# A change to a kernel

A Trainium2 kernel in raw Bass. Each change is traced through the code before it is run; then its result is given, and at the end why.

## The inputs

From the reference program:

~~~python
kernel_name = 'mk_pixart_seq_d1_seqx_r2_338e10'
~~~

The reference program's inputs, by name, type and shape:

~~~text
x: float32 [1, 4096, 512]
ctx_1024: float32 [1, 3202, 512]
cond_1024: float32 [1, 512]
L0_xcond_Wq: float32 [512, 512]
L0_xcond_bq: float32 [512]
L0_xcond_Wkv: float32 [512, 1024]
L0_xcond_bkv: float32 [1024]
L0_xcond_Wp: float32 [512, 512]
L0_xcond_bp: float32 [512]
L0_xcond_Wss_q: float32 [512, 1024]
L0_xcond_bss_q: float32 [1024]
L0_xcond_Wss_kv: float32 [512, 1024]
L0_xcond_bss_kv: float32 [1024]
~~~

## The kernel

This version passes the check below. Parts that the changes do not touch are left out, as marked.

~~~python
from contextlib import ExitStack
import concourse.bass as bass
# ... lines 3 to 9 stand in the diff
AX_X = mybir.AxisListType.X
RMAX = bass.bass_isa.ReduceOp.max
ds = bass.ds
EPS = 1e-5
NH = 16
SHIFT_OK_SUM = 1e25
SHIFT_OK_RECIP = 1e20
def cross_attention(nc, x, ctx, cond, Wq, bq, Wkv, bkv, Wp, bp, Wss_q, bss_q, Wss_kv, bss_kv, out):
    _, LQ, H = x.shape
    LKV = ctx.shape[1]
    DH = H // NH
    FT = H // P
    HG = P // DH
    NG = NH // HG
    QB = 512
    NB = LQ // QB
    TPB = QB // P
    NT = LKV // P
    TAIL = LKV - NT * P
    CT = 5
    NC = NT // CT
    KB = -(-LKV // QB)
    KP = KB * QB
    RING = 3
    PR = 5
    ADDS = NT - 1
    LAST = NG - 1
# ... lines 37 to 48 stand in the diff
    o_dram = nc.dram_tensor("o_sums", [H, LQ], F32).ap()
    l_dram = nc.dram_tensor("l_sums", [NH, LQ], F32).ap()
    r_dram = nc.dram_tensor("l_recip", [NH, LQ], F32).ap()
    START = 64
# ... lines 53 to 61 left out
    def prologue():
        with ExitStack() as st:
            def sb(name, shape, dt=F32):
                return st.enter_context(nc.sbuf_tensor(name, shape, dt))
            def sem(name):
                return st.enter_context(nc.semaphore(name))
            ident = sb("ident", [P, P])
# ... lines 69 to 81 left out
            bq_c = sb("bq_c", [P, FT])
            bk_c = sb("bk_c", [P, FT])
            bv0_b = sb("bv0_b", [P, TPB, P])
            bp_b = sb("bp_b", [P, H])
# ... lines 86 to 93 stand in the diff
            aggr = sb("aggr", [P, TPB, 2])
# ... lines 95 to 97 left out
            bank = st.enter_context(nc.psum_tensor("bank", [P, 8, 512], F32))
            consts = sem("consts")
# ... lines 100 to 107 left out
            ss_cols = sem("ss_cols")
# ... lines 109 to 115 stand in the diff
            sp_carrier = sem("sp_carrier_p")
            stat_step = sem("stat_step")
            h_ready = sem("h_ready")
# ... lines 119 to 132 stand in the diff
                    self.n = 2 * half + off
                    self.par = off % 2
                    self.use = half + off // 2
                    self.splits = NB * FT + (self.n - NB) if kv else self.n * FT
                    self.results = NB * FT + 2 * (self.n - NB) if kv else self.n * FT
                    self.m_tiles = 1 if kv else FT
                def token0(self):
                    return (self.n - NB) * QB if self.kv else self.n * QB
            N_ALL = NB + KB
# ... lines 142 to 157 left out
            with nc.Block() as block:
                @block.sync
                def _(sp):
# ... lines 161 to 167 left out
                    for w, weight in enumerate((Wss_q, Wss_kv)):
# ... lines 169 to 171 left out
                        if w == 0:
                            sp.dma_start(bp_b[:, :], bp.rearrange("(a n) -> a n", a=1)
                                         .broadcast_to([P, H])).then_inc(bp_in, 16)
                        first_load(w)
                    for b in blocks(sp):
                        cols = ds(b.token0(), QB)
                        if b.kv:
# ... lines 179 to 196 stand in the diff
                @block.gpsimd
                def _(pool):
                    raise_to_start(pool, from_start)
                    nc.gpsimd.memset(ident[:, :], 0.0).then_inc(consts, 1)
# ... lines 201 to 229 left out
                def _(pe):
# ... lines 231 to 258 left out
                    for b in blocks(pe):
                        if ahead(b, 1):
                            transposes(ahead(b, 1))
# ... lines 262 to 274 stand in the diff
                                                      start=(k == 0), stop=(k == FT - 1))
                            mm.then_inc(proj_done, 1)
                            for j in range(TPB):
                                for k in range(FT):
                                    mm = nc.tensor.matmul(bank[:, 5 + 2 * b.par, j * P:(j + 1) * P],
# ... lines 280 to 283 left out
                def _(act):
# ... lines 285 to 317 left out
                    for b in blocks(act):
                        if ahead(b, 1):
# ... lines 320 to 332 stand in the diff
                    nc.vector.tensor_scalar_add(silu_d[:, :], silu_e[:, :], 1.0).then_inc(silu_step, 1)
# ... lines 334 to 381 left out
                    nc.vector.tensor_scalar_add(mod[:, :, 0:FT], cols[:, :, 0:FT], 1.0)
                    nc.vector.tensor_copy(mod[:, :, FT:2 * FT], cols[:, :, FT:2 * FT]).then_inc(mod_ready, 1)
                    scale(Blk(0, 1, False))
                    for b in blocks(dve):
# ... lines 386 to 397 stand in the diff
                            nc.vector.tensor_tensor(vs[:, :, :].rearrange("p j f -> p (j f)"), bank[:, 5 + 2 * b.par, :],
                                                    bv0_b[:, :, :].rearrange("p j f -> p (j f)"),
                                                    ALU.add).then_inc(v_ready, 1)
    def attention_and_check():
        with ExitStack() as st:
            def sb(name, shape, dt=F32):
# ... lines 404 to 414 stand in the diff
            acc2 = sb("acc2", [P, HG, QB])
            o_sb = sb("o_sb", [P, QB])
            l_sb = sb("l_sb", [P, QB])
            ones = sb("ones", [P, DH])
            ones_blk = sb("ones_blk", [TAIL * HG, P])
            zero_bias = sb("zero_bias", [P, 1])
            s_max = sb("s_max", [P, 1])
# ... lines 422 to 427 left out
            W5 = H * 4
            work = sb("work", [P, 5 * W5])
            xt = work[:, 0:W5].rearrange("p (t q) -> p t q", t=FT)
            wk = work[:, W5:W5 + H].rearrange("p (t n) -> p t n", t=FT)
# ... lines 432 to 448 stand in the diff
            ring = st.enter_context(nc.psum_tensor("ring", [P, 2 * RING, 512], F32))
            o_ps = st.enter_context(nc.psum_tensor("o_ps", [P, 512], F32))
            l_ps = st.enter_context(nc.psum_tensor("l_ps", [P, 512], F32))
            consts = sem("consts_a")
            fills = sem("fills")
            exact_consts = sem("exact_consts")
            k_in = [sem(f"k_in{c}") for c in range(NC)]
            tail_in = sem("tail_in")
            q_in = [sem(f"q_in{i}") for i in range(2)]
            s_ready = sem("s_ready")
            e_done = sem("e_done")
            sample_ready = sem("sample_ready")
            sample_max = sem("sample_max")
            wait_carrier = sem("wait_carrier_a")
            sp_carrier = sem("sp_carrier")
# ... lines 464 to 470 stand in the diff
            m_rows = sem("m_rows")
# ... lines 472 to 489 left out
            l_taken = sem("l_taken")
            group_max = sem("group_max")
            rows_taken = sem("rows_taken")
# ... lines 493 to 499 stand in the diff
            on_ready = sem("on_ready")
# ... lines 501 to 507 stand in the diff
            AT_Y = (0, 9, 14, 19)
            AT_SAMPLE = 18
            class Unit:
                def __init__(self, G, half, par):
                    self.G, self.par = G, par
                    self.b = 2 * half + par
                    self.u = G * NB + self.b
                    self.use = G * (NB // 2) + half
                    self.starts_group = isinstance(half, int) and half == 0 and par == 0
# ... lines 517 to 520 left out
            def scores_done(U, n):
# ... lines 522 to 550 stand in the diff
                sp.wait_ge(o_taken, START + U.u + 1)
                sp.dma_start(o_dram[ds(g * P, P), ds(U.b * QB, QB)], o_sb[:, :]).then_inc(o_out, 16)
            def store_l(sp, g, U):
                sp.wait_ge(l_taken, START + U.u + 1)
# ... lines 555 to 565 left out
            class Task:
                def __init__(self, g, b):
                    self.g, self.b = g, b
                    self.t = g * KB + b
            def load_xt(sp, T):
                sp.wait_ge(kv_ready, START + 2 * T.t)
                sp.sem_inc(sp_carrier, 1)
                sp.dma_start(xt, xt_dram[:, ds(T.b * QB, QB)].rearrange("(t p) q -> p t q", p=P)).then_inc(xt_in, 16)
# ... lines 574 to 582 stand in the diff
                sp.wait_ge(v_done, START + T.t + 1)
                sp.dma_start(v_dram[cols, rows].rearrange("(j p) f -> p j f", p=P), v_st).then_inc(v_out, 16)
            def load_xy(sp, b, half):
                sp.wait_ge(y_out[half], START + 16 * b)
# ... lines 587 to 613 left out
            def transfers(sp):
                load_q(sp, 0, Unit(0, 0, 0))
                load_keys(sp, 0, 0, [0])
                for g in groups(sp):
# ... lines 618 to 628 left out
                    def unit(U, prev, nxt):
                        load_q(sp, g, nxt)
                        load_xt(sp, Task(g, U.b))
                        store_o(sp, g, prev)
                        store_v(sp, Task(g, prev.b))
                        store_l(sp, g, prev)
                        store_k(sp, Task(g, U.b))
                    with sp.Fori(1, NB // 2) as half:
                        unit(Unit(g, half - 1, 1), Unit(g, half - 1, 0), Unit(g, half, 0))
                        unit(Unit(g, half, 0), Unit(g, half - 1, 1), Unit(g, half, 1))
                    load_q(sp, g + 1, Unit(g + 1, 0, 0))
# ... lines 640 to 646 stand in the diff
                load_tail(sp, LAST, LAST)
# ... lines 648 to 709 left out
            def sample_maxima(pool):
                with pool.Fori(0, NG) as G:
                    pool.wait_ge(sample_max, G + 1)
# ... lines 713 to 749 stand in the diff
                    if t == 0:
                        pe.wait_ge(o_taken, START + U.u)
                    for h in range(HG):
                        cols = slice(h * DH, (h + 1) * DH)
# ... lines 754 to 760 left out
                def denominators(U, steps=(0, 1)):
                    for step in steps:
# ... lines 763 to 768 left out
                        else:
                            nc.tensor.matmul(l_ps[:, :], ones_blk[:, :], pt_tail[U.par][:, :], start=False, stop=True,
# ... lines 771 to 795 stand in the diff
                        pe.wait_ge(task_w_in, TASK_W * (T.g + 1))
                        pe.wait_ge(xt_in, 16 * (T.t + 1))
                        pe.wait_ge(l_taken, START + T.g * NB + T.b)
                    if half in (0, 1):
                        cols = slice(half * QB // 2, (half + 1) * QB // 2)
                        mm = nc.tensor.matmul(l_ps[:, cols], wk[:, k, :], xt[:, k, cols],
                                              start=(k == 0), stop=(k == FT - 1))
# ... lines 803 to 809 stand in the diff
                            mm = nc.tensor.matmul(l_ps[:, j * P:(j + 1) * P], xt[:, k, j * P:(j + 1) * P], wv[:, k, :],
                                                  start=(k == 0), stop=(k == FT - 1))
                            if i == FT * TPB - 1:
                                mm.then_inc(kv_ready, 1)
                def output_step(b, j, g, bank):
                    if g == 0:
                        if b == 0 and j == 0:
                            pe.wait_ge(wp_in, 16)
                        pe.wait_ge(on_ready, START + b + 1)
                    divided = o_in if b == NB - 1 else on
                    mm = nc.tensor.matmul(bank, divided[:, g, j * P:(j + 1) * P], wp[:, g, :],
                                          start=(g == 0), stop=(g == NG - 1))
# ... lines 822 to 852 stand in the diff
                    with pe.Fori(0, NG) as g:
                        with pe.Fori(0, NB // 2) as half:
# ... lines 855 to 868 stand in the diff
                            denominators(Unit(g - 1, NB // 2 - 1, 1), [t - AT_L])
                        project(Task(g, 0), t)
# ... lines 871 to 878 left out
                    def last_side(t):
                        if t == AT_L:
# ... lines 881 to 888 stand in the diff
                        unit(U[1], U[2], side_of(U[1], U[0]))
                        unit(U[2], U[3], side_of(U[2], U[1]))
                    unit(Unit(g, NB // 2 - 1, 1), Unit(g + 1, 0, 0), last_side)
# ... lines 892 to 917 left out
            def act_run(act, exact):
# ... lines 919 to 927 left out
                def unit(U, side):
                    for t in range(NT):
                        act.wait_ge(pv_done, START + NT * U.u + t - PR + 1)
                        if t < PR:
                            act.wait_ge(p_added, START + ADDS * (U.u - 1) + add_of(t + NT - PR))
                        else:
                            act.wait_ge(p_added, START + ADDS * U.u + add_of(t - PR))
                        for pair in range(2):
                            n = 2 * t + pair
                            act.wait_ge(s_ready, scores_done(U, n))
                            bank = 2 * (n % RING)
                            nc.scalar.activation(pt[t % PR][:, 2 * pair:2 * pair + 2, :], ring[:, bank:bank + 2, :],
                                                 ACT.Exp, scale=SCALE, bias=bias[:, :]).then_inc(e_done, 1)
                        side(t)
                    act.wait_ge(s_ready, scores_done(U, ITEMS - 1))
                    rows = TAIL * HG
                    nc.scalar.activation(pt_tail[U.par][:, :], ring[0:rows, 2 * ((ITEMS - 1) % RING), :],
                                         ACT.Exp, scale=SCALE, bias=bias[0:rows, :]).then_inc(e_done, 1)
                def new_shift(G):
                    if not (isinstance(G, int) and G == 0):
                        act.wait_ge(e_done, G * NB * ITEMS)
# ... lines 949 to 958 stand in the diff
                            for par in range(2):
                                U = Unit(g + NG, half, par)
                                unit(U, lambda t: None)
# ... lines 962 to 964 left out
                def side_of(prev, T, at_l=AT_L + 3):
                    def side(t):
                        if prev is not None and t == 0:
                            take_o(prev)
# ... lines 969 to 975 stand in the diff
                    before = None if isinstance(g, int) else Unit(g - 1, NB // 2 - 1, 1)
                    unit(Unit(g, 0, 0), side_of(before, Task(g, 0)))
# ... lines 978 to 989 left out
            def dve_run(dve, exact):
                def unit(U, side):
                    sums = (acc[U.par], acc2)
                    for t in [1] + list(range(3, NT)):
                        k = add_of(t)
                        dve.wait_ge(e_done, scores_done(U, 2 * t + 1))
                        if k == 1:
                            dve.wait_ge(l_ready, START + U.u - 1)
                        elif k == 2:
                            dve.wait_ge(p_added, START + ADDS * U.u)
                        else:
                            dve.wait_ge(p_added, START + ADDS * U.u + k - 2)
                        a = sums[(k - 1) % 2]
                        nc.vector.tensor_tensor(a[:, :, :], (pt[t - 1] if k <= 2 else a)[:, :, :], pt[t % PR][:, :, :],
                                                ALU.add).then_inc(p_added, 1)
                        side(t)
# ... lines 1006 to 1019 stand in the diff
                    nc.vector.tensor_tensor(v_st, l_ps[:, :].rearrange("p (j n) -> p j n", j=TPB), bv_b,
                                            ALU.add).then_inc(v_done, 1)
# ... lines 1022 to 1042 left out
                def row_maxima(v):
                    for hs in range(HG * TPB):
                        for part in range(3):
                            dve.wait_ge(rows_ready, 3 * (HG * TPB * v + hs) + part + 1)
                            src = o_ps[:, 0:P + TAIL] if part == 2 else \
                                ring[:, 3 * part:3 * part + 3, :].rearrange("p b n -> p (b n)")
                            nc.vector.reduce_max(m_part[:, hs, part:part + 1], src, AX_X).then_inc(rows_taken, 1)
                    dve.wait_ge(rows_taken, START + 3 * HG * TPB * (v + 1))
# ... lines 1051 to 1057 stand in the diff
                            for par in range(2):
                                U = Unit(g + NG, half, par)
# ... lines 1060 to 1082 stand in the diff
                            for j, at in enumerate(AT_Y):
                                if t == at + NG - 1:
                                    add_y(b - 2, j, l_ps[:, :])
# ... lines 1086 to 1116 left out
            with nc.Block() as block:
# ... lines 1118 to 1124 left out
                        store_reciprocals(sp)
# ... lines 1126 to 1132 stand in the diff
                    pool.wait_ge(consts, 3)
                    nc.gpsimd.affine_select(out=blk, in_=blk, compare_op=ALU.is_ge, fill=0.0, base=0,
                                            pattern=[[-TAIL, HG], [0, DH]], channel_multiplier=1).then_inc(consts, 1)
                    pool.wait_ge(consts, 4)
                    nc.gpsimd.affine_select(out=blk, in_=blk, compare_op=ALU.is_ge, fill=0.0, base=TAIL - 1,
# ... lines 1138 to 1149 stand in the diff
                @block.tensor
                def _(pe):
                    pe.wait_ge(consts, 5)
# ... lines 1153 to 1175 left out
    def exact_epilogue():
        with ExitStack() as st:
            def sb(name, shape, dt=F32):
                return st.enter_context(nc.sbuf_tensor(name, shape, dt))
            def sem(name):
                return st.enter_context(nc.semaphore(name))
# ... lines 1182 to 1288 left out
~~~

## The check

Each version is built for the chip and then run in the instruction-level simulator with its race detector on. The run must end, and the outputs must be finite and agree with the reference within bounds. A version can fail by a data race, a semaphore race, a deadlock, NaN or inf, wrong values, a read of memory that it has not written, or a refusal by the build. The simulator fills memory that was never written with NaN and refuses most reads of bytes that still belong to an earlier tile.

## Change 1, to the kernel above

~~~diff
--- before.py
+++ after.py
@@ -3,7 +3,6 @@
 from concourse import mybir
 P = 128
 F32 = mybir.dt.float32
-F32R = mybir.dt.float32r
 I32 = mybir.dt.int32
 ALU = mybir.AluOpType
 ACT = mybir.ActivationFunctionType
@@ -37,12 +36,11 @@
     ITEMS = 2 * NT + 1
     UNITS = NG * NB
     SCALE = float(DH) ** -0.5
-    SEL = P + TAIL
     assert DH == 32 and HG == 4 and TAIL * HG <= 32 and ITEMS % RING == 0 and NT % PR == 0 and NT % CT == 0
     assert LKV - (KB - 1) * QB == P + TAIL and NB % 2 == 0 and KB == NB - 1
     x2, ctx2, out2 = x[0], ctx[0], out[0]
-    q_dram = nc.dram_tensor("q_split", [2, H, LQ], F32).ap()
-    k_dram = nc.dram_tensor("k_split", [2, H, KP], F32).ap()
+    q_dram = nc.dram_tensor("q_full", [H, LQ], F32).ap()
+    k_dram = nc.dram_tensor("k_full", [H, KP], F32).ap()
     v_dram = nc.dram_tensor("v_full", [KP, H], F32).ap()
     xt_dram = nc.dram_tensor("ctx_t", [H, KP], F32).ap()
     xb_dram = nc.dram_tensor("x_bias", [LQ, H], F32).ap()
@@ -86,8 +84,7 @@
             xin = [sb(f"xin{i}", [P, TPB, H]) for i in range(2)]
             hn = [sb(f"hn{i}", [P, TPB, H]) for i in range(2)]
             xt = [sb(f"xt{i}", [P, FT, QB]) for i in range(2)]
-            hi = [sb(f"hi{i}", [P, FT, QB], F32R) for i in range(2)]
-            lo = [sb(f"lo{i}", [P, FT, QB], F32R) for i in range(2)]
+            qk = [sb(f"qk{i}", [P, FT, QB]) for i in range(2)]
             vs = sb("vs", [P, TPB, P])
             xb = sb("xb", [P, TPB, H])
             stats = sb("stats", [P, TPB, 6])
@@ -109,7 +106,6 @@
             mod_ready = sem("mod_ready")
             first_in = [sem(f"first_in{i}") for i in range(2)]
             x_in = [sem(f"x_in{i}") for i in range(2)]
-            hi_ready = sem("hi_ready")
             rstd_ready = sem("rstd_ready")
             xb_ready = sem("xb_ready")
             wait_carrier = sem("wait_carrier")
@@ -119,14 +115,14 @@
             t_ready = sem("t_ready")
             xt_ready = sem("xt_ready")
             proj_done = sem("proj_done")
-            lo_ready = sem("lo_ready")
+            qk_ready = sem("qk_ready")
             v_ready = sem("v_ready")
             xb_out = sem("xb_out")
             xt_out = [sem(f"xt_out{i}") for i in range(2)]
-            split_out = [sem(f"split_out{i}") for i in range(2)]
+            qk_out = [sem(f"qk_out{i}") for i in range(2)]
             v_out = sem("v_out")
-            from_start = [stat_step, h_ready, t_ready, xt_ready, proj_done, lo_ready, v_ready, v_out, xb_out]
-            from_start += split_out + xt_out
+            from_start = [stat_step, h_ready, t_ready, xt_ready, proj_done, qk_ready, v_ready, v_out, xb_out]
+            from_start += qk_out + xt_out
             class Blk:
                 def __init__(self, half, off, kv, last=False):
                     self.half, self.off, self.kv, self.last = half, off, kv, last
@@ -179,18 +175,17 @@
                             sp.wait_ge(xt_ready, START + FT * (b.n + 1))
                             sp.dma_start(xt_dram[:, cols].rearrange("(t p) q -> p t q", p=P),
                                          xt[b.par][:, :, :]).then_inc(xt_out[b.par], 16)
-                        dst = (k_dram if b.kv else q_dram)[:, 0:b.m_tiles * P, :]
-                        sp.wait_ge(lo_ready, START + b.splits + b.m_tiles)
+                        dst = (k_dram if b.kv else q_dram)[0:b.m_tiles * P, :]
+                        sp.wait_ge(qk_ready, START + b.splits + b.m_tiles)
                         sp.sem_inc(sp_carrier, 1)
-                        for part, tile in ((0, hi), (1, lo)):
-                            sp.dma_start(dst[part, :, cols].rearrange("(t p) q -> p t q", p=P),
-                                         tile[b.par][:, 0:b.m_tiles, :].bitcast(F32)).then_inc(split_out[b.par], 16)
+                        sp.dma_start(dst[:, cols].rearrange("(t p) q -> p t q", p=P),
+                                     qk[b.par][:, 0:b.m_tiles, :]).then_inc(qk_out[b.par], 16)
                         if b.kv:
                             sp.wait_ge(v_ready, START + b.n - NB + 1)
                             sp.dma_start(v_dram[cols, 0:P].rearrange("(j p) f -> p j f", p=P),
                                          vs[:, :, :]).then_inc(v_out, 16)
                     for par in range(2):
-                        sp.wait_ge(split_out[par], START + 32 * ((N_ALL + 1 - par) // 2))
+                        sp.wait_ge(qk_out[par], START + 16 * ((N_ALL + 1 - par) // 2))
                         sp.wait_ge(xt_out[par], START + 16 * ((KB + 1 - par) // 2))
                     sp.wait_ge(v_out, START + 16 * KB)
                     sp.wait_ge(xb_out, START + 16 * NB)
@@ -262,13 +257,13 @@
                         pe.wait_ge(xt_ready, START + FT * (b.n + 1))
                         if not b.kv:
                             for m in range(FT):
-                                pe.wait_ge(lo_ready, START + FT * (b.n - 1) + m + 1)
+                                pe.wait_ge(qk_ready, START + FT * (b.n - 1) + m + 1)
                                 for k in range(FT):
                                     mm = nc.tensor.matmul(bank[:, 4 + m, :], wq[:, k, m * P:(m + 1) * P],
                                                           xt[b.par][:, k, :], start=(k == 0), stop=(k == FT - 1))
                                 mm.then_inc(proj_done, 1)
                         else:
-                            pe.wait_ge(lo_ready, START + b.splits - 1)
+                            pe.wait_ge(qk_ready, START + b.splits - 1)
                             pe.wait_ge(v_ready, START + b.n - NB - 1)
                             for k in range(FT):
                                 mm = nc.tensor.matmul(bank[:, 4 + 2 * b.par, :], wk0[:, k, :], xt[b.par][:, k, :],
@@ -320,13 +315,6 @@
                             modulate(ahead(b, 1))
                             if not ahead(b, 1).kv:
                                 store_residual(ahead(b, 1))
-                        bias = bk_c if b.kv else bq_c
-                        act.wait_ge(split_out[b.par], START + 32 * b.use)
-                        for m in range(b.m_tiles):
-                            act.wait_ge(proj_done, START + b.results + m + 1)
-                            src = bank[:, 4 + (2 * b.par if b.kv else m), :]
-                            nc.scalar.activation(hi[b.par][:, m, :], src, ACT.Identity,
-                                                 bias=bias[:, m:m + 1]).then_inc(hi_ready, 1)
                 @block.vector
                 def _(dve):
                     dve.wait_ge(silu_step, 1)
@@ -386,12 +374,12 @@
                         if ahead(b, 2):
                             normalise(ahead(b, 2))
                         bias = bk_c if b.kv else bq_c
+                        dve.wait_ge(qk_out[b.par], START + 16 * b.use)
                         for m in range(b.m_tiles):
-                            dve.wait_ge(hi_ready, b.splits + m + 1)
+                            dve.wait_ge(proj_done, START + b.results + m + 1)
                             src = bank[:, 4 + (2 * b.par if b.kv else m), :]
-                            nc.vector.scalar_tensor_tensor(out=lo[b.par][:, m, :], in0=src, scalar=bias[:, m:m + 1],
-                                                           in1=hi[b.par][:, m, :].bitcast(F32),
-                                                           op0=ALU.add, op1=ALU.subtract).then_inc(lo_ready, 1)
+                            nc.vector.tensor_scalar(qk[b.par][:, m, :], src, bias[:, m:m + 1], None,
+                                                    ALU.add).then_inc(qk_ready, 1)
                         if b.kv:
                             dve.wait_ge(v_out, START + 16 * (b.n - NB))
                             dve.wait_ge(proj_done, START + b.results + 2)
@@ -404,11 +392,11 @@
                 return st.enter_context(nc.sbuf_tensor(name, shape, dt))
             def sem(name):
                 return st.enter_context(nc.semaphore(name))
-            ks = sb("ks", [P, HG, NT * P], F32R)
-            kt = sb("kt", [P, HG * SEL], F32R)
+            ks = sb("ks", [P, NT * P])
+            kt = sb("kt", [P, HG * TAIL])
             vg = sb("vg", [P, NT, P])
             vt = sb("vt", [TAIL * HG, P])
-            qs = [sb(f"qs{i}", [P, HG, QB], F32R) for i in range(2)]
+            qs = [sb(f"qs{i}", [P, QB]) for i in range(2)]
             pt = [sb(f"pt{i}", [P, HG, QB]) for i in range(PR)]
             pt_tail = [sb(f"pt_tail{i}", [TAIL * HG, QB]) for i in range(2)]
             acc = [sb(f"acc{i}", [P, HG, QB]) for i in range(2)]
@@ -432,17 +420,16 @@
             wv = work[:, W5 + H:W5 + 2 * H].rearrange("p (t n) -> p t n", t=FT)
             bk_c = work[:, 2 * W5 - 1:2 * W5]
             bv_b = work[:, W5 + 2 * H:W5 + 3 * H].rearrange("p (j n) -> p j n", j=TPB)
-            k_hi = work[:, 2 * W5:2 * W5 + H]
-            k_lo = work[:, 2 * W5 + H:2 * W5 + 2 * H]
+            k_st = work[:, 2 * W5:2 * W5 + H]
             v_st = work[:, 2 * W5 + 2 * H:2 * W5 + 3 * H].rearrange("p (j n) -> p j n", j=TPB)
             def quarter(i):
                 return work[:, i * W5:(i + 1) * W5].rearrange("p (g q) -> p g q", g=NG)
             wp, o_in, r_b, on, xy = (quarter(i) for i in range(5))
             l_all = sb("l_all", [P, NH * LQ // P])[:, :]
             r_all = sb("r_all", [P, NH * LQ // P])[:, :]
-            m_row = work[0:1, 0:W5].rearrange("p (h q) -> p h q", h=HG)
-            row_tail = work[0:1, W5:W5 + HG * SEL]
-            row1 = work[0:1, 2 * W5:2 * W5 + P]
+            m_row = work[:, 0:QB]
+            row_tail = work[:, W5:W5 + HG * TAIL]
+            row1 = work[:, 2 * W5:2 * W5 + P]
             ident = work[:, 3 * W5:3 * W5 + P]
             m_part = work[:, 4 * W5:4 * W5 + 3 * HG * TPB].rearrange("p (c k) -> p c k", k=3)
             m_col = work[:, 4 * W5 + H:4 * W5 + H + HG * TPB]
@@ -464,7 +451,6 @@
             shift_ready = sem("shift_ready")
             task_w_in = sem("task_w_in")
             xt_in = sem("xt_in")
-            hi_done = sem("hi_done")
             rows_ready = sem("rows_ready")
             m_ready = sem("m_ready")
             m_turned = sem("m_turned")
@@ -493,7 +479,7 @@
             o_out = sem("o_out")
             l_out = sem("l_out")
             kv_ready = sem("kv_ready")
-            lo_done = sem("lo_done")
+            k_done = sem("k_done")
             v_done = sem("v_done")
             k_out = sem("k_out")
             v_out = sem("v_out_a")
@@ -501,7 +487,7 @@
             y_added = sem("y_added")
             y_out = [sem(f"y_out{i}") for i in range(2)]
             from_start = [pv_done, p_added, o_ready, o_taken, l_ready, l_taken, group_max, rows_taken, o_out, l_out,
-                          kv_ready, lo_done, v_done, k_out, v_out, on_ready, y_added] + y_out
+                          kv_ready, k_done, v_done, k_out, v_out, on_ready, y_added] + y_out
             AT_L = 4
             AT_K = 7
             V_STEPS = (18, 18, 18, 19, 19, 19, 20, 20, 21, 21, 22, 22, 23, 23, 24, 24)
@@ -522,29 +508,23 @@
                 return U.u * ITEMS + n + 1
             def add_of(t):
                 return max(t - 1, 1) if t < 2 or t > 3 else 2
-            def tail_of(t, h):
-                return t[:, h * P:(h + 1) * P]
+            def rows_of(h):
+                return slice(h * DH, (h + 1) * DH)
             def load_q(sp, g, U):
                 sp.wait_ge(o_ready, START + U.u - 1)
-                for r in range(4):
-                    src = q_dram[r % 2, ds(g * P, P), ds(U.b * QB, QB)].rearrange("(h d) q -> d h q", d=DH)
-                    sp.dma_start(qs[U.par][r * DH:(r + 1) * DH, :, :].bitcast(F32), src).then_inc(q_in[U.par], 16)
+                sp.dma_start(qs[U.par][:, :], q_dram[ds(g * P, P), ds(U.b * QB, QB)]).then_inc(q_in[U.par], 16)
             def load_keys(sp, g, G, parts=range(NC)):
                 for c in parts:
                     sp.wait_ge(pv_done, START + (G * NB - 1) * NT + CT * (c + 1))
                     keys = slice(c * CT * P, (c + 1) * CT * P)
-                    for r in range(4):
-                        src = k_dram[r // 2, ds(g * P, P), keys].rearrange("(h d) k -> d h k", d=DH)
-                        sp.dma_start(ks[r * DH:(r + 1) * DH, :, keys].bitcast(F32), src).then_inc(k_in[c], 16)
+                    sp.dma_start(ks[:, keys], k_dram[ds(g * P, P), keys]).then_inc(k_in[c], 16)
                     sp.dma_start(vg[:, c * CT:(c + 1) * CT, :],
                                  v_dram[keys, ds(g * P, P)].rearrange("(t p) n -> p t n", p=P)).then_inc(k_in[c], 16)
             def load_tail(sp, g, G):
                 sp.wait_ge(o_ready, START + G * NB)
-                for r in range(4):
-                    src = k_dram[r // 2, ds(g * P, P), NT * P:LKV].rearrange("(h d) k -> d h k", d=DH)
-                    dst = kt[r * DH:(r + 1) * DH, :].rearrange("p (h c) -> p h c", c=SEL)[:, :, 0:TAIL]
-                    sp.dma_start(dst.bitcast(F32), src).then_inc(tail_in, 16)
                 for h in range(HG):
+                    sp.dma_start(kt[rows_of(h), h * TAIL:(h + 1) * TAIL],
+                                 k_dram[ds(g * P + h * DH, DH), NT * P:LKV]).then_inc(tail_in, 16)
                     sp.dma_start(vt[TAIL * h:TAIL * (h + 1), h * DH:(h + 1) * DH],
                                  v_dram[NT * P:LKV, ds(g * P + h * DH, DH)]).then_inc(tail_in, 16)
             def store_o(sp, g, U):
@@ -574,9 +554,8 @@
             def store_k(sp, T):
                 cols = ds(T.b * QB, QB)
                 rows = ds((T.g + 1) * P, P)
-                sp.wait_ge(lo_done, START + T.t + 1)
-                sp.dma_start(k_dram[0, rows, cols], k_hi).then_inc(k_out, 16)
-                sp.dma_start(k_dram[1, rows, cols], k_lo).then_inc(k_out, 16)
+                sp.wait_ge(k_done, START + T.t + 1)
+                sp.dma_start(k_dram[rows, cols], k_st).then_inc(k_out, 16)
             def store_v(sp, T):
                 cols = ds(T.b * QB, QB)
                 rows = ds((T.g + 1) * P, P)
@@ -640,7 +619,7 @@
                     store_o(sp, g, Unit(g, NB // 2 - 1, 0))
                     store_v(sp, Task(g, KB - 1))
                     store_l(sp, g, Unit(g, NB // 2 - 1, 0))
-                    sp.wait_ge(k_out, START + 32 * KB * (g + 1))
+                    sp.wait_ge(k_out, START + 16 * KB * (g + 1))
                     sp.wait_ge(v_out, START + 16 * KB * (g + 1))
                     load_keys(sp, g + 1, g + 1)
                 U = [Unit(LAST, b // 2, b % 2) for b in range(NB)]
@@ -713,37 +692,38 @@
                     pool.sem_inc(wait_carrier, 1)
                     nc.gpsimd.partition_all_reduce(g_max[:, :], s_max[:, :], P, RMAX).then_inc(group_max, 1)
             def pe_run(pe, exact):
-                def scores(U, n, first):
-                    bank = 2 * (n % RING)
-                    if n >= RING:
-                        pe.wait_ge(e_done, scores_done(U, n - RING))
-                    elif not first:
-                        pe.wait_ge(e_done, U.u * ITEMS + n - RING + 1)
-                        if n == 0 and U.starts_group:
-                            pe.wait_ge(k_in[0], 80 * (U.G + 1))
-                    if n == 0:
-                        pe.wait_ge(q_in[U.par], 64 * (U.use + 1))
-                    if n == ITEMS - 1:
-                        if U.starts_group and not exact:
-                            pe.wait_ge(tail_in, 128 * (U.G + 1))
+                def scores(U, t, first=False):
+                    if not first:
+                        pe.wait_ge(e_done, U.u * ITEMS + 2 * t - 1)
+                    if t == 0:
+                        pe.wait_ge(q_in[U.par], 16 * (U.use + 1))
+                    if U.starts_group and not exact and t % CT == 0:
+                        pe.wait_ge(k_in[t // CT], 32 * (U.G + 1))
+                    for h in range(HG):
+                        n, i = divmod(2 * t * 2 + h, 2)
+                        rows = rows_of(h)
+                        mm = nc.tensor.matmul(ring[:, 2 * (n % RING) + i, :], ks[rows, t * P:(t + 1) * P],
+                                              qs[U.par][rows, :], start=True, stop=not exact)
+                        if i == 1 and not exact:
+                            mm.then_inc(s_ready, 1)
+                    if exact:
                         for h in range(HG):
-                            mm = nc.tensor.matmul(ring[:, bank, :], tail_of(kt, h), qs[U.par][:, h, :],
-                                                  start=(h == 0), stop=(h == HG - 1 and not exact))
-                        if exact:
-                            for h in range(HG):
-                                mm = nc.tensor.matmul(ring[:, bank, :], tail_of(row_tail, h), m_row[0:1, h, :],
-                                                      start=False, stop=(h == HG - 1))
-                    else:
-                        t, pair = divmod(n, 2)
-                        if U.starts_group and not exact and pair == 0 and t % CT == 0 and t > 0:
-                            pe.wait_ge(k_in[t // CT], 80 * (U.G + 1))
-                        for i in range(2):
-                            h = 2 * pair + i
-                            mm = nc.tensor.matmul(ring[:, bank + i, :], ks[:, h, t * P:(t + 1) * P],
-                                                  qs[U.par][:, h, :], start=True, stop=not exact)
-                            if exact:
-                                mm = nc.tensor.matmul(ring[:, bank + i, :], row1[0:1, :], m_row[0:1, h, :],
-                                                      start=False, stop=True)
+                            n, i = divmod(2 * t * 2 + h, 2)
+                            rows = rows_of(h)
+                            mm = nc.tensor.matmul(ring[:, 2 * (n % RING) + i, :], row1[rows, :], m_row[rows, :],
+                                                  start=False, stop=True)
+                            if i == 1:
+                                mm.then_inc(s_ready, 1)
+                def tail_scores(U):
+                    bank = 2 * ((ITEMS - 1) % RING)
+                    pe.wait_ge(e_done, U.u * ITEMS + ITEMS - RING)
+                    if U.starts_group and not exact:
+                        pe.wait_ge(tail_in, 128 * (U.G + 1))
+                    mm = nc.tensor.matmul(ring[0:HG * TAIL, bank, :], kt[:, :], qs[U.par][:, :],
+                                          start=True, stop=not exact)
+                    if exact:
+                        mm = nc.tensor.matmul(ring[0:HG * TAIL, bank, :], row_tail[:, :], m_row[:, :],
+                                              start=False, stop=True)
                     mm.then_inc(s_ready, 1)
                 def weigh(U, t):
                     pe.wait_ge(e_done, scores_done(U, 2 * t + 1))
@@ -771,25 +751,33 @@
                                              skip_group_check=True).then_inc(l_ready, 1)
                 def unit(U, nxt, side):
                     for t in range(NT):
-                        for n in (2 * t + RING, 2 * t + RING + 1):
-                            if n < ITEMS:
-                                scores(U, n, exact)
-                            elif nxt is not None:
-                                scores(nxt, n - ITEMS, False)
+                        if t < NT - 1:
+                            scores(U, t + 1)
+                        else:
+                            tail_scores(U)
                         weigh(U, t)
                         if t == NT - 1:
+                            if nxt is not None:
+                                scores(nxt, 0)
                             weigh_tail(U)
                         side(t)
-                    if nxt is not None:
-                        scores(nxt, RING - 1, False)
-                def sample(G):
-                    pe.wait_ge(q_in[0], 64 * (Unit(G, 0, 0).use + 1))
-                    pe.wait_ge(k_in[0], 80 * (G + 1))
-                    pe.wait_ge(l_taken, START + Unit(G, 0, 0).u - 1)
+                def first_sample():
+                    pe.wait_ge(q_in[0], 16)
+                    pe.wait_ge(k_in[0], 32)
                     for h in range(HG):
-                        mm = nc.tensor.matmul(l_ps[:, h * P:(h + 1) * P], ks[:, h, 0:P], qs[0][:, h, 0:P],
+                        mm = nc.tensor.matmul(ring[:, h, 0:P], ks[rows_of(h), 0:P], qs[0][rows_of(h), 0:P],
                                               start=True, stop=True)
                     mm.then_inc(sample_ready, 1)
+                    pe.wait_ge(sample_max, 1)
+                def sample(G, h):
+                    if h == 0:
+                        pe.wait_ge(q_in[0], 16 * (Unit(G, 0, 0).use + 1))
+                        pe.wait_ge(k_in[0], 32 * (G + 1))
+                        pe.wait_ge(l_taken, START + Unit(G, 0, 0).u - 1)
+                    mm = nc.tensor.matmul(l_ps[:, h * P:(h + 1) * P], ks[rows_of(h), 0:P], qs[0][rows_of(h), 0:P],
+                                          start=True, stop=True)
+                    if h == HG - 1:
+                        mm.then_inc(sample_ready, 1)
                 def project(T, t):
                     half, k = divmod(t - AT_K, FT)
                     if t == AT_K:
@@ -803,7 +791,7 @@
                         if k == FT - 1 and half == 1:
                             mm.then_inc(kv_ready, 1)
                     if t == V_STEPS[0]:
-                        pe.wait_ge(lo_done, START + T.t + 1)
+                        pe.wait_ge(k_done, START + T.t + 1)
                     for i, at in enumerate(V_STEPS):
                         if at == t:
                             j, k = divmod(i, FT)
@@ -822,31 +810,32 @@
                     if g == NG - 1:
                         mm.then_inc(y_done, 1)
                 def row_maxima(U, v):
-                    pe.wait_ge(q_in[U.par], 64 * (U.use + 1))
+                    pe.wait_ge(q_in[U.par], 16 * (U.use + 1))
                     for c in range(NC):
-                        pe.wait_ge(k_in[c], 80 * (U.G + 1))
+                        pe.wait_ge(k_in[c], 32 * (U.G + 1))
                     pe.wait_ge(tail_in, 128 * (U.G + 1))
                     pe.wait_ge(o_taken, START + U.u)
-                    pe.wait_ge(exact_consts, 4 + HG)
+                    pe.wait_ge(exact_consts, 5 + 2 * HG)
                     chunks = [slice(c * 512, min((c + 1) * 512, NT * P)) for c in range((NT * P + 511) // 512)]
                     for hs in range(HG * TPB):
                         h, sub = divmod(hs, TPB)
-                        q = qs[U.par][:, h, sub * P:(sub + 1) * P]
+                        rows = rows_of(h)
+                        q = qs[U.par][rows, sub * P:(sub + 1) * P]
                         for part in range(3):
                             pe.wait_ge(rows_taken, START + 3 * (HG * TPB * v + hs) + part - 2)
                             if part < 2:
                                 for c in range(3 * part, 3 * part + 3):
-                                    mm = nc.tensor.matmul(ring[:, c, :], q, ks[:, h, chunks[c]], start=True, stop=True)
+                                    mm = nc.tensor.matmul(ring[:, c, :], q, ks[rows, chunks[c]], start=True, stop=True)
                             else:
-                                nc.tensor.matmul(o_ps[:, 0:P], q, ks[:, h, chunks[6]], start=True, stop=True)
-                                mm = nc.tensor.matmul(o_ps[:, P:P + TAIL], q, kt[:, h * SEL:h * SEL + TAIL],
+                                nc.tensor.matmul(o_ps[:, 0:P], q, ks[rows, chunks[6]], start=True, stop=True)
+                                mm = nc.tensor.matmul(o_ps[:, P:P + TAIL], q, kt[rows, h * TAIL:(h + 1) * TAIL],
                                                       start=True, stop=True)
                             mm.then_inc(rows_ready, 1)
                     pe.wait_ge(m_ready, v + 1)
                     for hs in range(HG * TPB):
                         h, sub = divmod(hs, TPB)
-                        mm = nc.tensor.matmul(ring[0:1, h, sub * P:(sub + 1) * P], m_col[:, hs:hs + 1], ident[:, :],
-                                              start=True, stop=True)
+                        mm = nc.tensor.matmul(ring[h * DH:h * DH + 1, 0, sub * P:(sub + 1) * P], m_col[:, hs:hs + 1],
+                                              ident[:, :], start=True, stop=True)
                     mm.then_inc(m_turned, 1)
                     pe.wait_ge(m_rows, v + 1)
                 if exact:
@@ -855,14 +844,12 @@
                             for par in range(2):
                                 U = Unit(g + NG, half, par)
                                 row_maxima(U, g * NB + U.b)
-                                for n in range(RING):
-                                    scores(U, n, True)
+                                scores(U, 0, True)
                                 unit(U, None, lambda t: None)
                                 denominators(U)
                     return
-                sample(0)
-                for n in range(RING):
-                    scores(Unit(0, 0, 0), n, True)
+                first_sample()
+                scores(Unit(0, 0, 0), 0, True)
                 for g in groups(pe):
                     def first_side(t):
                         if 0 <= t - AT_L < 2 and not isinstance(g, int):
@@ -881,8 +868,8 @@
                             pe.wait_ge(v_done, START + KB * (g + 1))
                         if 0 <= t - AT_L < 2:
                             denominators(Unit(g, NB // 2 - 1, 0), [t - AT_L])
-                        if t == AT_SAMPLE:
-                            sample(g + 1)
+                        if 0 <= t - AT_SAMPLE < HG:
+                            sample(g + 1, t - AT_SAMPLE)
                     unit(Unit(g, 0, 0), Unit(g, 0, 1), first_side)
                     with pe.Fori(1, NB // 2) as half:
                         U = [Unit(g, half - 1, 0), Unit(g, half - 1, 1), Unit(g, half, 0), Unit(g, half, 1)]
@@ -949,10 +936,10 @@
                     act.wait_ge(group_max, START + G + 1)
                     nc.scalar.activation(shift[:, :], g_max[:, :], ACT.Copy, scale=-SCALE).then_inc(shift_ready, 1)
                     act.wait_ge(shift_ready, G + 1)
-                def split_hi(T):
+                def take_k(T):
                     act.wait_ge(kv_ready, START + 2 * T.t + 1)
-                    act.wait_ge(k_out, START + 32 * T.t)
-                    nc.scalar.activation(k_hi.bitcast(F32R), l_ps[:, :], ACT.Identity, bias=bk_c).then_inc(hi_done, 1)
+                    act.wait_ge(k_out, START + 16 * T.t)
+                    nc.scalar.activation(k_st, l_ps[:, :], ACT.Identity, bias=bk_c).then_inc(k_done, 1)
                 if exact:
                     with act.Fori(0, NG) as g:
                         with act.Fori(0, NB // 2) as half:
@@ -969,7 +956,7 @@
                         if prev is not None and t == at_l:
                             take_l(prev)
                         if T is not None and t == AT_K + 2 * FT + 1:
-                            split_hi(T)
+                            take_k(T)
                     return side
                 new_shift(0)
                 for g in groups(act):
@@ -1006,14 +993,14 @@
                     dve.wait_ge(p_added, START + ADDS * U.u + ADDS - 1)
                     nc.vector.tensor_tensor(sums[0][:, :, :], sums[0][:, :, :], acc2[:, :, :],
                                             ALU.add).then_inc(p_added, 1)
+                def first_sample():
+                    dve.wait_ge(sample_ready, 1)
+                    nc.vector.tensor_reduce(s_max[:, :], ring[:, 0:HG, 0:P], op=ALU.max, axis=mybir.AxisListType.XY
+                                            ).then_inc(sample_max, 1)
                 def take_sample(G):
                     dve.wait_ge(sample_ready, G + 1)
                     dve.wait_ge(group_max, START + G)
                     nc.vector.reduce_max(s_max[:, :], l_ps[:, :], AX_X).then_inc(sample_max, 1)
-                def split_lo(T):
-                    dve.wait_ge(hi_done, T.t + 1)
-                    nc.vector.scalar_tensor_tensor(out=k_lo.bitcast(F32R), in0=l_ps[:, :], scalar=bk_c, in1=k_hi,
-                                                   op0=ALU.add, op1=ALU.subtract).then_inc(lo_done, 1)
                 def take_v(T):
                     dve.wait_ge(kv_ready, START + 2 * T.t + 2)
                     dve.wait_ge(v_out, START + 16 * T.t)
@@ -1051,7 +1038,9 @@
                     nc.vector.tensor_reduce(m_col[:, :], m_part[:, :, :], op=ALU.max, axis=AX_X,
                                             negate=True).then_inc(m_ready, 1)
                     dve.wait_ge(m_turned, v + 1)
-                    nc.vector.tensor_copy(m_row[0:1, :, :], ring[0:1, 0:HG, :]).then_inc(m_rows, 1)
+                    for h in range(HG):
+                        i = nc.vector.tensor_copy(m_row[h * DH:h * DH + 1, :], ring[h * DH:h * DH + 1, 0, :])
+                    i.then_inc(m_rows, 1)
                 if exact:
                     with dve.Fori(0, NG) as g:
                         with dve.Fori(0, NB // 2) as half:
@@ -1060,23 +1049,21 @@
                                 row_maxima(g * NB + U.b)
                                 unit(U, lambda t: None)
                     return
-                take_sample(0)
+                first_sample()
                 for g in groups(dve):
-                    def task_side(T, before):
+                    def task_side(last, before):
                         def side(t):
                             if before is not None and t == 1:
                                 take_v(before)
-                            if T is not None and t == AT_K + 2 * FT + 1:
-                                split_lo(T)
-                            if T is None and t == AT_SAMPLE + 1:
+                            if last and t == AT_SAMPLE + HG:
                                 take_sample(g + 1)
                         return side
-                    unit(Unit(g, 0, 0), task_side(Task(g, 0), None))
+                    unit(Unit(g, 0, 0), task_side(False, None))
                     with dve.Fori(1, NB // 2) as half:
                         U = [Unit(g, half - 1, 0), Unit(g, half - 1, 1), Unit(g, half, 0)]
                         for before, now in ((U[0], U[1]), (U[1], U[2])):
-                            unit(now, task_side(Task(g, now.b), Task(g, before.b)))
-                    unit(Unit(g, NB // 2 - 1, 1), task_side(None, Task(g, KB - 1)))
+                            unit(now, task_side(False, Task(g, before.b)))
+                    unit(Unit(g, NB // 2 - 1, 1), task_side(True, Task(g, KB - 1)))
                 for b in range(NB):
                     def side(t):
                         if b >= 2:
@@ -1126,7 +1113,7 @@
                 @block.gpsimd
                 def _(pool):
                     raise_to_start(pool, from_start)
-                    nc.gpsimd.memset(kt[:, :].bitcast(F32), 0.0).then_inc(consts, 1)
+                    nc.gpsimd.memset(kt[:, :], 0.0).then_inc(consts, 1)
                     nc.gpsimd.memset(vt[:, :], 0.0).then_inc(consts, 1)
                     nc.gpsimd.memset(ones_blk[:, :], 1.0).then_inc(consts, 1)
                     blk = ones_blk[:, :].rearrange("p (h d) -> p h d", h=HG)
@@ -1138,12 +1125,15 @@
                                             pattern=[[TAIL, HG], [0, DH]], channel_multiplier=-1).then_inc(consts, 1)
                     sample_maxima(pool)
                     with again(pool):
-                        nc.gpsimd.memset(row1, 1.0).then_inc(exact_consts, 1)
+                        nc.gpsimd.memset(row1, 0.0).then_inc(exact_consts, 1)
                         nc.gpsimd.memset(row_tail, 0.0).then_inc(exact_consts, 1)
+                        nc.gpsimd.memset(m_row, 0.0).then_inc(exact_consts, 1)
                         nc.gpsimd.memset(ident, 0.0).then_inc(exact_consts, 1)
-                        pool.wait_ge(exact_consts, 3)
+                        pool.wait_ge(exact_consts, 4)
                         for h in range(HG):
-                            nc.gpsimd.memset(row_tail[:, h * SEL:h * SEL + TAIL], 1.0).then_inc(exact_consts, 1)
+                            nc.gpsimd.memset(row1[h * DH:h * DH + 1, :], 1.0).then_inc(exact_consts, 1)
+                            nc.gpsimd.memset(row_tail[h * DH:h * DH + 1, h * TAIL:(h + 1) * TAIL], 1.0
+                                             ).then_inc(exact_consts, 1)
                         nc.gpsimd.affine_select(out=ident, in_=ident, compare_op=ALU.not_equal, fill=1.0,
                                                 base=0, pattern=[[-1, P]], channel_multiplier=1
                                                 ).then_inc(exact_consts, 1)
~~~

### Trace

1. Hunks in order.
- `F32R` and `SEL` removed; `q_dram`, `k_dram` become `[H, LQ]`, `[H, KP]`.
- Prologue: `hi`/`lo` become `qk`; `hi_ready` goes; `lo_ready`, `split_out` become `qk_ready`, `qk_out` (32 to 16 per block); the ACT split goes and DVE writes `qk` from `bank`.
- Attention tiles: `ks [P, NT*P]`, `kt [P, HG*TAIL]`, `qs [P, QB]`; `k_st`; `m_row`, `row_tail`, `row1` span 128 partitions; `hi_done` goes, `lo_done` becomes `k_done`.
- Loads: `q_in` 64 to 16, `k_in` 80 to 32, `tail_in` DMAs reshaped, `k_out` 32 to 16.
- PE `scores`: four matmuls per key tile on partition slices `rows_of(h)`, one `e_done` wait; new `tail_scores`, `unit` order, `first_sample` into `ring`, `sample(G, h)` into `l_ps`.
- `row_maxima`: row slices, `exact_consts` 5 + 2*HG, output at `ring[h*DH, 0]`.
- ACT `take_k`; DVE `first_sample`, `split_lo` removed, `take_sample` at t = 22, four `m_row` copies.
- Pool: more memsets on the exact path.

2. Sizes. DH = 32 and NH = 16 give H = 512, FT = 4, HG = 4, NG = 4. `V_STEPS` reaching 24 and `chunks[6]` of width P give NT = 25, ITEMS = 51, tail bank `2*(50 % 3)` = 4.

3. Prologue. Can DVE overwrite `qk[par]` under its store? `dve.wait_ge(qk_out[b.par], START + 16 * b.use)` counts one DMA per earlier use, which closes it. The removed ACT block carried the `split_out` and `proj_done` waits; both reappear on DVE. PE and SP wait on `qk_ready` with the old counts, one increment per m. `tensor_scalar` has one PSUM input and an SBUF pointer scalar, legal on DVE.

4. DMA counts. `load_keys`: 2 DMAs per chunk, 32. `load_tail`: 4 + 4 DMAs, 128. `load_q`: 16. `store_k`: 16, matching `16 * T.t` and `16 * KB * (g + 1)`. Off-diagonal blocks of `kt` keep the Pool memset, covered by `pe.wait_ge(consts, 5)`. `k_dram` rows 0 to 127 come from the prologue, later rows from `store_k`, as the row offsets show.

5. Ring reuse in `scores(U, t)`. Items n = 2t, 2t+1 take slots n % 3. The wait is `e_done >= 51u + 2t - 1`, meaning items up to 2t-2 are done.
- t = 1: items 2, 3 in banks 4,5 and 0,1; item 3 reuses item 0's slot; wait 51u+1 covers item 0.
- t = 12: items 24, 25 reuse slots of 21, 22; wait 51u+23 covers item 22.
- t = 24: items 48, 49; wait 51u+47 covers item 46.
- `tail_scores`: bank 4 last held item 47; wait 51u+48 covers it.
- `scores(nxt, 0)`: banks 0 to 3 held items 48, 49; wait 51(u+1)-1 = 51u+50 covers both; ACT may read bank 4, a different bank.
All slots are free when written.

6. Deadlock in that order? `scores(U, t+1)` needs item 2t, whose ACT side waits `pv_done` for t-5 and `p_added` for earlier tiles, all issued before. `weigh(U, t)` then needs item 2t+1, signalled by `scores(U, t)`. At t = 24 the tail signals `s_ready` 51 before `weigh_tail`. `s_ready` rises 2 per tile plus 1, total 51. No cycle appears.

7. `first_sample`. Four row-tile matmuls write `ring[:, h, 0:P]`, banks 0 to 3, one each. DVE reduces them after `sample_ready >= 1`; `pe.wait_ge(sample_max, 1)` holds `scores(Unit(0,0,0), 0, True)` until the read ends. The single increment on the last matmul is sound, since the Trainium skill's "TensorE: Matmul & The Clock Gate" states that matmuls complete in program order.

8. `k_st` and `l_ps` for tasks. ACT alone now reads `l_ps` in `take_k` after `kv_ready`, and PE waits `k_done` at t = 18 before the V steps. `take_k` runs at ACT t = 16, after items 32, 33, which PE signals at its t = 15; `kv_ready` comes at PE t = 14. That order holds.

9. `sample(G, h)`. `l_ps` is `[P, 512]` fp32, one 2 KiB bank. Head h writes `l_ps[:, h*P:(h+1)*P]` on all 128 partitions, with operands `ks[rows_of(h), 0:P]` starting at partition 0, 32, 64, 96: four different row tiles. The old code used full-height operands here. The calls fall at t = 18, 19, 20, 21 of the last unit of group g, first met at g = 0. The Trainium skill's "PSUM — Partial Sum Buffer" states that different row tiles may not use one bank at once, that software must synchronise them, and that two such writes to one bank and quadrant raise a collision. Is sample h ordered after sample h-1?
- h = 0 at t = 18 carries no increment: only `if h == HG - 1: mm.then_inc(sample_ready, 1)`.
- At t = 19 PE waits `e_done >= 51u + 39` in `scores(U, 20)`, item 38. Item 38 waited on `s_ready` from `scores(U, 19)`, issued at t = 18 before sample 0. It implies nothing about sample 0.
- `weigh(U, 19)` waits `e_done >= scores_done(U, 39)` = 51u+40, item 39, also from `scores(U, 19)`. Again earlier than sample 0.
- At t = 20 `scores(U, 21)` waits item 40, from `scores(U, 20)`, issued after sample 0. So sample 2 is ordered after sample 0, but no semaphore chain orders neighbours h-1 and h.
Between neighbours stand four score matmuls and the `weigh` matmuls. Matmuls start and end in order, but that does not forbid overlap, and no wait states completion. Whether the detector accepts intervening matmuls as separation, the Trainium skill does not say. On the printed lines, a same-bank pair of row tiles lacks a semaphore order.

10. `sample` against readers. DVE `take_sample` at t = 22 waits `sample_ready >= G+1`; DVE visits t in [1, 3..24], so 22 occurs. The `l_taken` wait at h = 0 is unchanged. Each matmul has `start=True, stop=True` on its own columns, so cleared bits lose nothing.

11. Exact path. `exact_consts`: 4 memsets, 8 memsets, 1 select = 13 = 5 + 8. In `row_maxima` consecutive heads write `o_ps` and `ring` from different row tiles, three parts apart; the wait `rows_taken >= ... + part - 2` covers the read of the same part one step earlier, which follows that write. The `m_col` turns use separate column quadrants of bank 0. `m_row` is zeroed in full before use. In exact `scores` each bank gets both matmuls from one row tile. The condition in `again` is left out.

12. Weighing. Counts, slots and first reads close in steps 3 to 8, 10 and 11; SBUF use shrinks. The open point is step 9: row-tile writes h-1 and h into the one bank `l_ps`, on every run from group 0's last unit, with no wait that implies completion of the earlier one. A pass would rest on the intervening matmuls counting as separation; no printed line closes it. The forecast is a PSUM bank conflict reported as a data race.

Verdict before the run: it fails with a data race (chance of passing: 42 in 100).

### Result

The version failed with a data race.

~~~text
PsumBankConflict: PSUM bank conflict (core 0): PE WRITE(l_ps) and the earlier PE WRITE(l_ps) both use PSUM bank 7, partitions 0-31, and nothing orders them: the earlier instruction is PE instruction #2318 and engine PE is only synchronized with PE instructions through #2313. PSUM collision: two Tensor Engine matmuls from different row tiles (stationary operands at SBUF partitions 0 and 32, tiling mode 32x128) write the same PSUM bank quadrant (partitions 0-127 and 0-127) without ordering. The PE array runs different row tiles of one tiling mode concurrently; on trn2 this is NRT error 1004 (PSUM_COLLISION) at 4 or more fp32 columns per matmul and silently wrong sums at 1-2 columns.
Prior Instruction I-3961 :  PE Matmult wait:S[l_taken]>=71 out=[dt.float32@l_ps_set:[[512, 128], [1, 128]]] in=[dt.float32@qs0_set:[[512, 32], [1, 128]], dt.float32@ks_set:[[3200, 32], [1, 128]]] start_tensor_calc=True stop_tensor_calc=True tile_size=(32, 128) tile_position=(0, 0) 
Current Instruction I-3972 :  PE Matmult out=[dt.float32@l_ps_set+128:[[512, 128], [1, 128]]] in=[dt.float32@qs0_set+16384:[[512, 32], [1, 128]], dt.float32@ks_set+102400:[[3200, 32], [1, 128]]] start_tensor_calc=True stop_tensor_calc=True tile_size=(32, 128) tile_position=(32, 0) 
~~~

## Trying a fix

Step 9 found it: bank 7 is `l_ps`, #2318 is head 0's `sample`, and I-3972 is head 1's at tile_position (32, 0). Waits reach only #2313, the last matmul of `scores(U, 19)`. Spacing the heads two tiles apart lets existing `e_done` waits cover each predecessor.

~~~diff
--- before.py
+++ after.py
@@ -869,6 +869,6 @@
                         if 0 <= t - AT_L < 2:
                             denominators(Unit(g, NB // 2 - 1, 0), [t - AT_L])
-                        if 0 <= t - AT_SAMPLE < HG:
-                            sample(g + 1, t - AT_SAMPLE)
+                        if t in range(AT_SAMPLE, AT_SAMPLE + 2 * HG, 2):
+                            sample(g + 1, (t - AT_SAMPLE) // 2)
                     unit(Unit(g, 0, 0), Unit(g, 0, 1), first_side)
                     with pe.Fori(1, NB // 2) as half:
@@ -1056,5 +1056,5 @@
                             if before is not None and t == 1:
                                 take_v(before)
-                            if last and t == AT_SAMPLE + HG:
+                            if last and t == AT_SAMPLE + 2 * (HG - 1):
                                 take_sample(g + 1)
                         return side
~~~

Heads run at t = 18, 20, 22 and 24. Before head 1, `weigh(U, 20)` waits for item 41, whose scores follow head 0; later pairs repeat this. DVE reads at t = 24, when its remaining work blocks nothing PE needs there, so no cycle appears. The row tiles of `row_maxima` on the exact path stay separated by `rows_taken`. A later fault hidden by this stop, in the exact path or left-out lines, is the remaining risk. Chance of passing: 83 in 100.

The patched version passed the check.

The run confirms that existing `e_done` waits suffice when heads lie two tiles apart. That cures the fault in the simulator's check, though the patched version was not run on a chip. No wait was added and the row slices stay. Head 3 and `take_sample` move later, to t = 24. Naming #2313 as the last matmul of `scores(U, 19)` rests partly on left-out lines of `weigh`, and the argument that no cycle appears at t = 24 rests partly on the left-out lines of `weigh_tail`.

## Why change 1 failed

The rule is in the Trainium skill's "PSUM — Partial Sum Buffer": different row tiles may not use one bank at once, and software must order them. Before the change `ks[:, h, 0:P]` spanned 128 partitions, so all four heads used one row tile, for which queue order was enough. On a chip an overlap raises status 1004; whether this pair overlaps across the intervening matmuls is not run.

The trace in hindsight. The trace's forecast was right, by the right cause. Step 9 decided it, by following the `e_done` waits back past the earlier sample. The result settles that step's doubt: intervening matmuls do not count as separation. Its remark that sample 2 is ordered after sample 0 already held the repair, which the patched version uses by running the heads two tiles apart. Step 2 inferred NT = 25, which the row length 3200 of `ks` confirms. Steps 3, 6 and 11 rested partly on left-out lines; the patched version leaves the printed parts they discuss unchanged, and it passed. The condition in `again` is left out, so the printed text does not show whether that run took the exact path of step 11.

To carry over. When a change slices matmul operands into row tiles, list the PSUM bank and quadrants each one writes. For the detector, two row tiles of one tiling mode sharing a bank quadrant need separate banks or quadrants, an explicit drain between them, or a wait that reaches the completion increment of the earlier matmul, or of a matmul issued after it; program order and matmuls in between, without such a wait or drain, do not order them there.
